# A change to a kernel

A Trainium2 kernel in raw Bass. Each change is traced through the code before it is run; then its result is given, and at the end why.

## The inputs

From the reference program:

~~~python
kernel_name = 'mk_xattn_ffn_d2_seqx_r8_992da3'
~~~

The reference program's inputs, by name, type and shape:

~~~text
x: float32 [128, 64, 128]
ctx_1024: float32 [128, 64, 128]
itok_BxS2_0_2047: int32 [128, 64]
mask_SxS2_bk1: bool [64, 64]
mask_BxS2_bf0: bool [128, 64]
L0_xattn_Wq: float32 [128, 128]
L0_xattn_bq: float32 [128]
L0_xattn_Wk: float32 [128, 128]
L0_xattn_bk: float32 [128]
L0_xattn_Wv: float32 [128, 128]
L0_xattn_bv: float32 [128]
L0_xattn_Wo: float32 [128, 128]
L0_xattn_bo: float32 [128]
L0_ffn_Wg: float32 [128, 8]
L0_ffn_W1: float32 [8, 128, 512]
L0_ffn_W2: float32 [8, 512, 128]
L1_xattn_Wq: float32 [128, 128]
L1_xattn_bq: float32 [128]
L1_xattn_Wk: float32 [128, 128]
L1_xattn_bk: float32 [128]
L1_xattn_Wv: float32 [128, 128]
L1_xattn_bv: float32 [128]
L1_xattn_Wo: float32 [128, 128]
L1_xattn_bo: float32 [128]
L1_ffn_W_fc: float32 [512, 128]
L1_ffn_W_proj: float32 [128, 512]
~~~

## The kernel

This version passes the check below. Parts that the changes do not touch are left out, as marked.

~~~python
from contextlib import ExitStack
import concourse.bass as bass
from concourse import mybir
ALU = mybir.AluOpType
ACT = mybir.ActivationFunctionType
# ... lines 6 to 12 stand in the diff
BATCH, SEQ, DIM = 128, 64, 128
HEADS, HEAD = 16, 8
TOKENS = BATCH * SEQ
TILES = 4
CHUNK = TILES * P
CHUNKS = TOKENS // CHUNK
HALVES = 2 * TILES
HH = HEADS // 2
PAIRS = HEADS // 2
VW = 2 * (HEAD + 1)
EXPERTS, FF = 8, 512
FC = FF // P
# ... lines 25 to 57 stand in the diff
        def sb(name, shape, dt=F32):
            return ctx.enter_context(nc.sbuf_tensor(name, shape, dt))
        def sem(name):
            return ctx.enter_context(nc.semaphore(name))
        bank = [ctx.enter_context(nc.psum_tensor(f"bank{i}", [P, 512], F32)) for i in range(8)]
        x = sb("x", [P, CHUNKS * TILES, DIM])
        ident = sb("ident", [P, P])
        identb = sb("identb", [P, P], BF16)
        head_mask = sb("head_mask", [P, HH])
# ... lines 67 to 73 stand in the diff
        w2 = sb("w2", [P, EXPERTS * FC, DIM])
        w_fc = sb("w_fc", [P, FF])
        w_proj = sb("w_proj", [P, FC, DIM])
        pad_words = sb("pad_words", [P, CHUNKS * TILES, SEQ // 4], U32)
        attn_words = sb("attn_words", [P, SEQ // 4], U32)
        mask_add = sb("mask_add", [P, CHUNKS * TILES, SEQ], BF16)
# ... lines 80 to 87 stand in the diff
        ctxT = sb("ctxT", [P, CHUNK])
        kT = sb("kT", [P, 2 * TILES, SEQ])
        k_masked = [sb(f"k_masked{i}", [P, 2 * TILES, HH, SEQ]) for i in range(2)]
        q_masked = sb("q_masked", [P, TILES, 2, P])
        v_ext = [sb(f"v_ext{i}", [P, TILES * 2, PAIRS, VW]) for i in range(2)]
        row_max = [sb(f"row_max{i}", [P, HH]) for i in range(2)]
        shifted = [sb(f"shifted{i}", [P, HH, SEQ]) for i in range(2)]
        probsT = [sb(f"probsT{i}", [P, 4, P]) for i in range(2)]
        rsum = sb("rsum", [P, HEADS])
        o_norm = sb("o_norm", [P, DIM])
        oT = sb("oT", [P, P])
# ... lines 99 to 103 left out
        gsum = sb("gsum", [P, TILES])
        ssum = sb("ssum", [P, TILES])
        gexp = sb("gexp", [P, TILES, EXPERTS])
# ... lines 107 to 116 stand in the diff
        s_out = [sem(f"s_out{i}") for i in range(2)]
        s_setup = sem("s_setup")
        n_const = 0
        x_d = d["x"].rearrange("(n p) d -> p n d", p=P)
        ctx_d = d["ctx"].rearrange("(n p) d -> p n d", p=P)
        out_d = d["out"].rearrange("(n p) d -> p n d", p=P)
        A = [dict() for _ in range(2)]
# ... lines 124 to 134 stand in the diff
            return [t[:, bass.ds(c * TILES + j, 1), :].rearrange("p a d -> p (a d)") for j in range(TILES)]
        def chunk_of(t, c):
            return t[:, bass.ds(c * TILES, TILES), :]
        @block.sync
        def _(sp):
            def const(dst, src, **how):
                sp.dma_start(dst, src, **how).then_inc(s_const, 16)
            const(ident[:, :], d["ident"])
            const(head_mask[:, :], d["head_mask"])
            sp.dma_start(ctx_in[0][:, :, :], ctx_d[:, 0:TILES, :]).then_inc(A[0]["ctx_in0"], 16)
            sp.dma_start(x[:, 0:TILES, :], x_d[:, 0:TILES, :]).then_inc(s_x[0], 16)
            for l in range(2):
                for i, n in enumerate(("Wq", "Wk", "Wv", "Wo")):
                    const(w_attn[l][:, i, :], d[f"{n}{l}"])
                for i, n in enumerate(("bq", "bk")):
# ... lines 150 to 158 stand in the diff
                m = d["pad_mask"].rearrange("(a n b) k -> a b n k", a=1, b=2)[:, b, :, :]
                const(pad_words[64 * b:64 * b + 64, :, :], m.broadcast_to([64, CHUNKS * TILES, SEQ // 4]))
            const(lower[:, :, :], d["lower"])
# ... lines 162 to 166 left out
            sp.dma_start(ctx_in[1][:, :, :], ctx_d[:, TILES:2 * TILES, :]).then_inc(A[0]["ctx_in1"], 16)
            sp.dma_start(chunk_of(x, 1), chunk_of(x_d, 1)).then_inc(s_x[1], 16)
            with sp.Fori(0, CHUNKS // 2 - 1) as i:
                for p in range(2):
                    c = 2 * i + p
                    sp.wait_ge(s_x[p], 16 * (i + 1))
                    sp.dma_start(chunk_of(x, c + 2), chunk_of(x_d, c + 2)).then_inc(s_x[p], 16)
                    sp.wait_ge(A[0]["ctx_turned"], c + 1)
                    sp.dma_start(ctx_in[p][:, :, :], chunk_of(ctx_d, c + 2)).then_inc(A[0][f"ctx_in{p}"], 16)
            sp.wait_ge(A[0]["ctx_turned"], CHUNKS)
            for p in range(2):
                sp.dma_start(ctx_in[p][:, :, :], chunk_of(ctx_d, p)).then_inc(A[1][f"ctx_in{p}"], 16)
            with sp.Fori(0, CHUNKS // 2 - 1) as i:
                for p in range(2):
                    sp.wait_ge(A[1]["ctx_turned"], 2 * i + p + 1)
                    sp.dma_start(ctx_in[p][:, :, :], chunk_of(ctx_d, 2 * i + p + 2)).then_inc(A[1][f"ctx_in{p}"], 16)
            with sp.Fori(0, CHUNKS // 2) as i:
                for p in range(2):
                    sp.wait_ge(F["out"], 2 * i + p + 1)
# ... lines 186 to 192 stand in the diff
            for p in range(2):
                dve.memset(v_ext[p][:, :, :, :], 0.0)
            dve.drain()
# ... lines 196 to 280 stand in the diff
                dve.wait_ge(M["gate"], c + 1)
                dve.tensor_copy(logits[:, :, :], bank[5][:, 0:TILES * EXPERTS].rearrange("p (j e) -> p j e", j=TILES))
                dve.drain()
# ... lines 284 to 290 left out
                dve.drain()
                t = top[:, :].rearrange("p (j a) -> p j a", a=1).broadcast_to([P, TILES, EXPERTS])
                dve.tensor_tensor(gexp[:, :, :], logits[:, :, :], t, ALU.subtract).then_inc(M["dist"], 1)
# ... lines 294 to 311 left out
                dve.drain()
                r = ssum[:, :].rearrange("p (j a) -> p j a", a=1).broadcast_to([P, TILES, EXPERTS])
                dve.tensor_tensor(comb[:, :, :], comb[:, :, :], r, ALU.mult)
                dve.drain()
            def experts(c, last):
                route(c)
                dve.tensor_copy(acc[:, :, :], chunk_of(x, c))
                for e in range(EXPERTS):
                    dve.drain()
                    dve.wait_ge(M["y"], EXPERTS * c + e + 1)
                    for j in range(TILES):
                        ins = dve.scalar_tensor_tensor(out=acc[:, j, :], in0=bank[6 + e % 2][:, j * P:j * P + P],
                                                       scalar=comb[:, j, e:e + 1], in1=acc[:, j, :],
# ... lines 325 to 379 stand in the diff
                s = A[l]
                def take_ctx(c):
                    act.wait_ge(s["ctx_turned"], c + 1)
                    copy(ctxT[:, :], bank[5][:, :]).then_inc(s["ctx_evac"], 1)
# ... lines 384 to 391 left out
                def mask_k(c, p, heads):
                    if heads[0] == 0:
                        act.wait_ge(s["k_evac"], c + 1)
                    for h in heads:
                        last = act.activation(k_masked[p][:, :, h, :], kT[:, :, :], ACT.Copy,
                                              scale=head_mask[:, h:h + 1])
                    if heads[-1] == HH - 1:
                        last.then_inc(s["k_ready"], 1)
                def take_x(c):
                    act.wait_ge(s["x_turned"], c + 1)
                    copy(xT[:, :], bank[5][:, :]).then_inc(s["x_evac"], 1)
                def take_q(c):
                    act.wait_ge(s["q_made"], c + 1)
                    for b in range(2):
                        for g in range(2):
                            q = slice(64 * b, 64 * b + 64)
                            last = act.activation(
                                q_masked[q, :, g, q],
                                bank[5][q, g * 256:(g + 1) * 256].rearrange("p (j k) -> p j k", j=TILES),
                                ACT.Identity, bias=b_qk[l][q, 0, g:g + 1])
                    last.then_inc(s["q_ready"], 1)
                def exponent(c, u):
# ... lines 414 to 456 stand in the diff
                copy(xT[:, :], bank[4][:, :]).then_inc(s["x_evac"], 1)
            def relu(dst, n, s, slot):
                act.wait_ge(s["hidden"], n + 1)
                act.activation(dst, bank[slot][:, :], ACT.Relu).then_inc(s["relu"], 1)
            def experts(c, last):
                act.wait_ge(M["dist"], c + 1)
                act.activation(gexp[:, :, :], gexp[:, :, :], ACT.Exp).then_inc(M["gexp"], 1)
                for e in range(EXPERTS):
# ... lines 465 to 487 stand in the diff
            pe.wait_ge(s_setup, 1)
            def turn(dst, src, done):
                for j in range(TILES):
                    last = pe.transpose(dst[:, j * P:(j + 1) * P], src[:, j, :], ident[:, :])
                last.then_inc(done, 1)
            def attention(l):
                s = A[l]
                wq, wk, wv, wo = (w_attn[l][:, i, :] for i in range(4))
                def turn_ctx(c, i, p):
                    pe.wait_ge(s[f"ctx_in{p}"], 16 * (i + 1))
                    turn(bank[5], ctx_in[p], s["ctx_turned"])
# ... lines 499 to 506 left out
                def make_k(c):
                    pe.wait_ge(s["ctx_evac"], c + 1)
                    project(bank[6], wk, ctxT, s["k_made"])
# ... lines 510 to 512 left out
                def make_q(c):
                    pe.wait_ge(s["x_evac"], c + 1)
                    project(bank[5], wq, xT, s["q_made"])
                def make_v(c):
                    pe.wait_ge(s["k_evac"], c + 1)
                    w = wv.rearrange("c (h r d) -> c h r d", h=PAIRS, r=2)
                    for a in range(2 * TILES):
                        for h2 in range(2):
                            last = pe.matmul(bank[6][64 * h2:64 * h2 + 64, a * 64:(a + 1) * 64]
                                             .rearrange("p (h d) -> p h d", h=PAIRS),
                                             ctxT[:, a * 64:(a + 1) * 64], w[:, :, h2, :], start=True, stop=True)
                    last.then_inc(s["v_made"], 1)
                def scores(c, p, u):
                    j, g = u // 2, u % 2
                    if u == 0:
                        pe.wait_ge(s["k_ready"], c + 1)
                        pe.wait_ge(s["q_ready"], c + 1)
                    if l == 1:
                        m = mask_add[:, bass.ds(c * TILES + j, 1), :].broadcast_to([P, HH, SEQ])
                        pe.matmul(bank[g][:, :].rearrange("p (h k) -> p h k", h=HH), identb[:, :], m,
                                  start=True, stop=False)
                    pe.matmul(bank[g][:, :], q_masked[:, j, g, :],
                              k_masked[p][:, g * TILES + j, :, :].rearrange("p h k -> p (h k)"),
                              start=(l == 0), stop=True).then_inc(s["scores"], 1)
                def turn_scores(c, u):
                    pe.wait_ge(s["sub"], HALVES * c + u + 1)
                    v = shifted[u % 2][:, :, :].rearrange("p (m r) k -> p m (r k)", r=2)
                    for m in range(4):
                        last = pe.transpose(bank[2 + u % 2][:, m * P:(m + 1) * P], v[:, m, :], ident[:, :])
                    last.then_inc(s["turned"], 1)
                def weigh(c, p, u):
                    j, g = u // 2, u % 2
                    pe.wait_ge(s["exp"], HALVES * c + u + 1)
                    if u == 0:
                        pe.wait_ge(s["v_ready"], c + 1)
                    for m in range(4):
                        h = 4 * g + m
                        last = pe.matmul(bank[4][:, h * 2 * VW:(h + 1) * 2 * VW].rearrange("p (b n) -> p b n", b=2),
                                         probsT[u % 2][:, m, :], v_ext[p][:, 2 * j:2 * j + 2, h, :],
# ... lines 552 to 613 stand in the diff
                for j in range(TILES):
                    last = pe.matmul(bank[5][:, j * EXPERTS:(j + 1) * EXPERTS], xT[:, j * P:(j + 1) * P],
                                     w_gate[:, :], start=True, stop=True)
                last.then_inc(M["gate"], 1)
            def up(c, e, first):
                for f in range(FC):
                    if not (first and e == 0):
                        pe.wait_ge(M["relu"], EXPERTS * FC * c + FC * e + f + 1 - FC)
                    pe.matmul(bank[f][:, :], w1[:, e, f * P:(f + 1) * P], xT[:, :],
                              start=True, stop=True).then_inc(M["hidden"], 1)
            def down(c, e, first):
                if not (first and e < 2):
                    pe.wait_ge(M["added"], EXPERTS * c + e + 1 - 2)
                pe.wait_ge(M["relu"], EXPERTS * FC * c + FC * (e + 1))
# ... lines 628 to 632 left out
            def experts(c, first, last):
# ... lines 634 to 637 left out
                if not last:
                    pe.wait_ge(M["xhat"], c + 2)
# ... lines 640 to 643 left out
            pe.wait_ge(M["xhat"], 1)
# ... lines 645 to 647 left out
            with pe.Fori(1, CHUNKS - 1) as c:
                experts(c, False, False)
# ... lines 650 to 665 stand in the diff
                for j in range(TILES):
                    for f in range(FC):
# ... lines 668 to 682 stand in the diff
           L1_xattn_Wq, L1_xattn_bq, L1_xattn_Wk, L1_xattn_bk, L1_xattn_Wv, L1_xattn_bv, L1_xattn_Wo, L1_xattn_bo,
           L1_ffn_W_fc, L1_ffn_W_proj):
# ... lines 685 to 710 left out
~~~

## The check

Each version is built for the chip and then run in the instruction-level simulator with its race detector on. The run must end, and the outputs must be finite and agree with the reference within bounds. A version can fail by a data race, a semaphore race, a deadlock, NaN or inf, wrong values, a read of memory that it has not written, or a refusal by the build. The simulator fills memory that was never written with NaN and refuses most reads of bytes that still belong to an earlier tile.

## Change 1, to the kernel above

~~~diff
--- before.py
+++ after.py
@@ -6,7 +6,6 @@
 AX = mybir.AxisListType
 F32 = mybir.dt.float32
 BF16 = mybir.dt.bfloat16
-I32 = mybir.dt.int32
 U8 = mybir.dt.uint8
 U32 = mybir.dt.uint32
 P = 128
@@ -25,33 +24,7 @@
 SCALE = HEAD ** -0.5
 EPS = 1e-5
 MASKED = -3.0e38
-MAGIC = 0x5F3759DF
-NEWTON = 4
 STEPS, BETA, THRESHOLD = 5, 0.9, 1.0
-def layer_norm(nc, dve, x_tiles, stats, meanvar, var, guess, tmp, xhat, done):
-    for j in range(TILES):
-        dve.bn_stats(stats[:, j, :], x_tiles[j])
-    dve.drain()
-    for j in range(TILES):
-        dve.bn_aggr(meanvar[:, j, :], stats[:, j, :])
-    dve.drain()
-    dve.tensor_scalar(var[:, :], meanvar[:, :, 1], EPS, None, ALU.add)
-    dve.drain()
-    dve.tensor_scalar(guess[:, :].bitcast(I32), var[:, :].bitcast(I32), 1, None, ALU.logical_shift_right)
-    dve.drain()
-    dve.tensor_scalar(guess[:, :].bitcast(I32), guess[:, :].bitcast(I32), -1.0, float(MAGIC), ALU.mult, ALU.add)
-    dve.drain()
-    for _ in range(NEWTON):
-        dve.tensor_tensor(tmp[:, :], guess[:, :], guess[:, :], ALU.mult)
-        dve.drain()
-        dve.scalar_tensor_tensor(out=tmp[:, :], in0=tmp[:, :], scalar=-0.5, in1=var[:, :], op0=ALU.mult, op1=ALU.mult)
-        dve.drain()
-        dve.scalar_tensor_tensor(out=guess[:, :], in0=tmp[:, :], scalar=1.5, in1=guess[:, :], op0=ALU.add, op1=ALU.mult)
-        dve.drain()
-    for j in range(TILES):
-        last = dve.tensor_scalar(xhat[:, j, :], x_tiles[j], meanvar[:, j, 0:1], guess[:, j:j + 1],
-                                 ALU.subtract, ALU.mult)
-    last.then_inc(done, 1)
 def program(nc, d):
     ctx = ExitStack()
     with ctx:
@@ -67,7 +40,7 @@
         lower = sb("lower", [P, EXPERTS, EXPERTS])
         w_attn = [sb(f"w_attn{l}", [P, 4, DIM]) for l in range(2)]
         b_qk = [sb(f"b_qk{l}", [P, 2, 2]) for l in range(2)]
-        b_v = [sb(f"b_v{l}", [P, PAIRS, HEAD]) for l in range(2)]
+        b_v = [sb(f"b_v{l}", [P, 1]) for l in range(2)]
         b_o = [sb(f"b_o{l}", [P, DIM]) for l in range(2)]
         w_gate = sb("w_gate", [P, EXPERTS])
         w1 = sb("w1", [P, EXPERTS, FF])
@@ -80,8 +53,12 @@
         stats = sb("stats", [P, TILES, 6])
         meanvar = sb("meanvar", [P, TILES, 2])
         var = sb("var", [P, TILES])
-        guess = sb("guess", [P, TILES])
-        ln_tmp = sb("ln_tmp", [P, TILES])
+        eps = sb("eps", [P, TILES])
+        shift = sb("shift", [P, TILES])
+        power = sb("power", [P, TILES])
+        rstd = sb("rstd", [P, TILES])
+        square = sb("square", [P, TILES])
+        x_bias = [sb(f"x_bias{i}", [P, TILES, DIM]) for i in range(2)]
         xhat = sb("xhat", [P, TILES, DIM])
         xT = sb("xT", [P, CHUNK])
         ctx_in = [sb(f"ctx_in{i}", [P, TILES, DIM]) for i in range(2)]
@@ -107,10 +84,10 @@
         comb = sb("comb", [P, TILES, EXPERTS])
         hid = [sb(f"hid{i}", [P, FC, CHUNK]) for i in range(2)]
         acc = sb("acc", [P, TILES, DIM])
-        y_sb = sb("y_sb", [P, CHUNK])
+        y_sb = [sb(f"y_sb{i}", [P, CHUNK]) for i in range(2)]
         mem = sb("mem", [P, CHUNK])
-        neg = sb("neg", [P, CHUNK])
-        spikes = sb("spikes", [P, CHUNK])
+        neg = [sb(f"neg{t}", [P, CHUNK]) for t in range(STEPS)]
+        spikes = [sb(f"spikes{i}", [P, STEPS, CHUNK], BF16) for i in range(2)]
         result = [sb(f"result{i}", [P, TILES, DIM]) for i in range(2)]
         s_const = sem("s_const")
         s_x = [sem(f"s_x{i}") for i in range(2)]
@@ -124,11 +101,11 @@
         for l in range(2):
             for name in ("ctx_in0", "ctx_in1", "ctx_turned", "x_turned", "k_made", "q_made", "v_made", "scores",
                          "turned", "pv", "o_turned", "wo", "ctx_evac", "x_evac", "k_evac", "k_ready", "q_ready",
-                         "exp", "o_evac", "xhat", "sub", "o_norm", "v_ready", "residual"):
+                         "exp", "o_evac", "stats", "rstd", "xhat", "x_bias", "sub", "o_norm", "v_ready", "residual", "bias"):
                 A[l][name] = sem(f"s{l}_{name}")
-        M = {n: sem(f"sm_{n}") for n in ("xhat", "x_turned", "x_evac", "gate", "dist", "gexp", "hidden", "relu",
+        M = {n: sem(f"sm_{n}") for n in ("stats", "rstd", "xhat", "x_turned", "x_evac", "gate", "dist", "gexp", "hidden", "relu",
                                          "y", "added")}
-        F = {n: sem(f"sf_{n}") for n in ("xhat", "x_turned", "x_evac", "hidden", "relu", "square", "y", "y_evac",
+        F = {n: sem(f"sf_{n}") for n in ("stats", "rstd", "xhat", "spikes", "count",  "x_turned", "x_evac", "hidden", "relu", "square", "y", "y_evac",
                                          "out")}
         block = ctx.enter_context(nc.Block())
         def tiles_of(t, c):
@@ -150,9 +127,7 @@
                     for b in range(2):
                         const(b_qk[l][64 * b:64 * b + 64, i, :], d[f"{n}{l}"].rearrange("(g p) -> p g", g=2),
                               allow_slow_non_contiguous=True)
-                for h2 in range(2):
-                    v = d[f"bv{l}"].rearrange("(a h r d) -> a h r d", a=1, h=PAIRS, r=2)[:, :, h2, :]
-                    const(b_v[l][64 * h2:64 * h2 + 64, :, :], v.broadcast_to([64, PAIRS, HEAD]))
+                const(b_v[l][:, :], d[f"bv{l}"].rearrange("(p a) -> p a", a=1))
                 const(b_o[l][:, :], d[f"bo{l}"].rearrange("(a d) -> a d", a=1).broadcast_to([P, DIM]))
             for b in range(2):
                 const(attn_words[64 * b:64 * b + 64, :], d["attn_mask"])
@@ -186,7 +161,7 @@
                     sp.dma_start(chunk_of(out_d, 2 * i + p), result[p][:, :, :]).then_inc(s_out[p], 16)
             for p in range(2):
                 sp.wait_ge(s_out[p], 16 * (CHUNKS // 2))
-        N_CONST = 16 * (2 + 2 * (4 + 4 + 2 + 1) + 4 + 6)
+        N_CONST = 16 * (2 + 2 * (4 + 4 + 1 + 1) + 4 + 6)
         @block.vector
         def _(dve):
             dve.memset(q_masked[:, :, :, :], 0.0)
@@ -196,85 +171,96 @@
             for p in range(2):
                 for h2 in range(2):
                     dve.memset(v_ext[p][64 * h2:64 * h2 + 64, :, :, h2 * (HEAD + 1) + HEAD], 1.0)
-            for l in range(2):
-                dve.memset(rsum[:, 8 * l:8 * l + 8], 0.0).then_inc(A[l]["residual"], 1)
             dve.wait_ge(s_const, N_CONST)
             dve.tensor_copy(identb[:, :], ident[:, :])
             am = attn_words[:, :].bitcast(U8).rearrange("p (a k) -> p a k", a=1).broadcast_to([P, CHUNKS * TILES, SEQ])
             dve.tensor_tensor(mask_add[:, :, :], pad_words[:, :, :].bitcast(U8), am, ALU.max)
             dve.drain()
             dve.tensor_scalar(mask_add[:, :, :], mask_add[:, :, :], MASKED, None, ALU.mult).then_inc(s_setup, 1)
-            def norm_chunk(c, done):
-                layer_norm(nc, dve, tiles_of(x, c), stats, meanvar, var, guess, ln_tmp, xhat, done)
+            def take_stats(c):
+                for j, t in enumerate(tiles_of(x, c)):
+                    dve.bn_stats(stats[:, j, :], t)
+            def mean_var(done):
+                for j in range(TILES):
+                    last = dve.bn_aggr(meanvar[:, j, :], stats[:, j, :])
+                last.then_inc(done, 1)
             def attention(l):
                 s = A[l]
-                def prepare_x(c, i, p):
-                    if l == 0:
-                        dve.wait_ge(s_x[p], 16 * (i + 1))
-                    norm_chunk(c, s["xhat"])
-                def take_v(c, p):
-                    dve.wait_ge(s["v_made"], c + 1)
-                    for h2 in range(2):
-                        q = slice(64 * h2, 64 * h2 + 64)
-                        last = dve.tensor_tensor(
-                            v_ext[p][q, :, :, h2 * (HEAD + 1):h2 * (HEAD + 1) + HEAD],
-                            bank[6][q, :].rearrange("p (a h d) -> p a h d", a=2 * TILES, h=PAIRS),
-                            b_v[l][q, :, :].rearrange("p (a h) d -> p a h d", a=1).broadcast_to(
-                                [64, 2 * TILES, PAIRS, HEAD]), ALU.add)
-                    last.then_inc(s["v_ready"], 1)
-                def shift(c, u):
+                def top_score(c, u):
                     dve.wait_ge(s["scores"], HALVES * c + u + 1)
-                    sc = bank[u % 2][:, :].rearrange("p (h k) -> p h k", h=HH)
-                    dve.tensor_reduce(row_max[u % 2][:, :], sc, AX.X, ALU.max)
-                    dve.drain()
+                    dve.tensor_reduce(row_max[u % 2][:, :], bank[u % 2][:, :].rearrange("p (h k) -> p h k", h=HH),
+                                      AX.X, ALU.max)
+                def mask_top(u):
                     if l == 1:
                         dve.tensor_scalar(row_max[u % 2][:, :], row_max[u % 2][:, :], 4.0, 0.25, ALU.mult, ALU.mult)
                         dve.drain()
+                def shift(u):
                     m = row_max[u % 2][:, :].rearrange("p (h a) -> p h a", a=1).broadcast_to([P, HH, SEQ])
-                    dve.tensor_tensor(shifted[u % 2][:, :, :], sc, m, ALU.subtract).then_inc(s["sub"], 1)
-                def normalise(c, j):
+                    dve.tensor_tensor(shifted[u % 2][:, :, :], bank[u % 2][:, :].rearrange("p (h k) -> p h k", h=HH),
+                                      m, ALU.subtract).then_inc(s["sub"], 1)
+                outputs = bank[4][:, 0:PAIRS * 2 * VW].rearrange("p (h b r d) -> p h b r d", h=PAIRS, b=2, r=2)
+                r = rsum[:, :].rearrange("p (h r) -> p h r", r=2)
+                def invert_sums(c, j):
                     dve.wait_ge(s["pv"], TILES * c + j + 1)
-                    o = bank[4][:, 0:PAIRS * 2 * VW].rearrange("p (h b r d) -> p h b r d", h=PAIRS, b=2, r=2)
-                    r = rsum[:, :].rearrange("p (h r) -> p h r", r=2)
-                    for b in range(2):
-                        q = slice(64 * b, 64 * b + 64)
-                        dve.reciprocal(r[q, :, :], o[q, :, b, :, HEAD])
-                    dve.drain()
+                    dve.reciprocal(r, outputs[:, :, 0, :, HEAD])
+                def normalise():
                     for b in range(2):
                         q = slice(64 * b, 64 * b + 64)
                         last = dve.tensor_tensor(
-                            o_norm[q, :].rearrange("p (h r d) -> p h r d", h=PAIRS, r=2), o[q, :, b, :, 0:HEAD],
+                            o_norm[q, :].rearrange("p (h r d) -> p h r d", h=PAIRS, r=2),
+                            outputs[q, :, b, :, 0:HEAD],
                             r[q, :, :].rearrange("p h (r a) -> p h r a", a=1).broadcast_to([64, PAIRS, 2, HEAD]),
                             ALU.mult)
                     last.then_inc(s["o_norm"], 1)
-                def residual(c):
+                def residual(c, p):
                     dve.wait_ge(s["wo"], c + 1)
-                    xc = chunk_of(x, c)
-                    dve.tensor_tensor(acc[:, :, :], bank[7][:, :].rearrange("p (j d) -> p j d", j=TILES), xc, ALU.add)
+                    dve.wait_ge(s["x_bias"], c + 1)
+                    dve.tensor_tensor(chunk_of(x, c), bank[7][:, :].rearrange("p (j d) -> p j d", j=TILES),
+                                      x_bias[p][:, :, :], ALU.add).then_inc(s["residual"], 1)
+                def chunk(c, i, p, first, last):
+                    top_score(c, 0)
+                    for u in range(HALVES):
+                        before = (u - 4) // 2 if u in (4, 6) else 3 if u == 0 and not first else None
+                        if u == 0 and not first:
+                            invert_sums(c - 1, 3)
+                        if u == 4:
+                            invert_sums(c, 0)
+                        if u == 6:
+                            invert_sums(c, 1)
+                        dve.drain()
+                        mask_top(u)
+                        shift(u)
+                        if before is not None:
+                            normalise()
+                        if u == 2 and not first:
+                            residual(c - 1, 1 - p)
+                        if u == 2 and not last:
+                            if l == 0:
+                                dve.wait_ge(s_x[1 - p], 16 * i)
+                            take_stats(c + 1)
+                        if u == 3 and not last:
+                            mean_var(s["stats"])
+                        if u + 1 < HALVES:
+                            top_score(c, u + 1)
+                    invert_sums(c, 2)
                     dve.drain()
-                    bo = b_o[l][:, :].rearrange("p (a d) -> p a d", a=1).broadcast_to([P, TILES, DIM])
-                    dve.tensor_tensor(xc, acc[:, :, :], bo, ALU.add).then_inc(s["residual"], 1)
-                def chunk(c, i, p, last):
-                    for u in range(HALVES):
-                        shift(c, u)
-                        if u == 1 and not last:
-                            prepare_x(c + 1, i + p, 1 - p)
-                        if u == 4:
-                            normalise(c, 0)
-                        if u == 6:
-                            normalise(c, 1)
-                    normalise(c, 2)
-                    if not last:
-                        take_v(c + 1, 1 - p)
-                    normalise(c, 3)
-                    residual(c)
-                prepare_x(0, 0, 0)
-                take_v(0, 0)
+                    normalise()
+                dve.wait_ge(s["bias"], 1)
+                dve.tensor_tensor(b_o[l][:, :], b_o[l][:, :], bank[7][:, 0:DIM], ALU.add).then_inc(s["bias"], 1)
+                if l == 0:
+                    dve.wait_ge(s_x[0], 16)
+                take_stats(0)
+                dve.drain()
+                mean_var(s["stats"])
+                chunk(0, 1, 0, True, False)
                 with dve.Fori(0, CHUNKS // 2 - 1) as i:
                     for p in range(2):
-                        chunk(2 * i + p, i, p, False)
-                for p in range(2):
-                    chunk(CHUNKS - 2 + p, CHUNKS // 2 - 1, p, p == 1)
+                        chunk(2 * i + 1 + p, i + 2, 1 - p, False, False)
+                chunk(CHUNKS - 1, 0, 1, False, True)
+                invert_sums(CHUNKS - 1, 3)
+                dve.drain()
+                normalise()
+                residual(CHUNKS - 1, 1)
                 dve.drain()
             attention(0)
             def route(c):
@@ -325,55 +311,108 @@
                                                        op0=ALU.mult, op1=ALU.add)
                     ins.then_inc(M["added"], 1)
                     if e == 3 and not last:
-                        norm_chunk(c + 1, M["xhat"])
+                        take_stats(c + 1)
+                        dve.drain()
+                        mean_var(M["stats"])
                 dve.drain()
                 dve.tensor_copy(chunk_of(x, c), acc[:, :, :])
                 dve.drain()
-            norm_chunk(0, M["xhat"])
+            take_stats(0)
+            dve.drain()
+            mean_var(M["stats"])
             with dve.Fori(0, CHUNKS - 1) as c:
                 experts(c, False)
             experts(CHUNKS - 1, True)
             attention(1)
-            def spiking(c, p, last, stored):
-                for f in range(FC):
-                    dve.wait_ge(F["relu"], FC * c + f + 1)
-                    dve.tensor_tensor(hid[p][:, f, :], hid[p][:, f, :], hid[p][:, f, :], ALU.mult)\
-                       .then_inc(F["square"], 1)
-                if not last:
-                    norm_chunk(c + 1, F["xhat"])
-                dve.wait_ge(F["y"], c + 1)
-                dve.tensor_copy(y_sb[:, :], bank[6][:, :])
-                dve.tensor_scalar(neg[:, :], bank[6][:, :], -1.0, None, ALU.mult).then_inc(F["y_evac"], 1)
-                dve.drain()
-                dve.tensor_scalar(spikes[:, :], neg[:, :], -THRESHOLD, None, ALU.is_lt)
-                for _ in range(STEPS - 1):
-                    dve.scalar_tensor_tensor(out=mem[:, :], in0=neg[:, :], scalar=-BETA, in1=y_sb[:, :],
+            def spiking(c, p, last):
+                dve.wait_ge(F["y_evac"], c + 1)
+                for t in range(STEPS - 1):
+                    dve.scalar_tensor_tensor(out=mem[:, :], in0=neg[t][:, :], scalar=-BETA, in1=y_sb[p][:, :],
                                              op0=ALU.mult, op1=ALU.add)
+                    if t == 0 and not last:
+                        take_stats(c + 1)
+                    if t == 1 and not last:
+                        mean_var(F["stats"])
                     dve.drain()
-                    dve.scalar_tensor_tensor(out=neg[:, :], in0=neg[:, :], scalar=-THRESHOLD, in1=mem[:, :],
-                                             op0=ALU.is_lt, op1=ALU.subtract)
-                    dve.drain()
-                    dve.scalar_tensor_tensor(out=spikes[:, :], in0=neg[:, :], scalar=-THRESHOLD, in1=spikes[:, :],
-                                             op0=ALU.is_lt, op1=ALU.add)
-                dve.drain()
+                    dve.scalar_tensor_tensor(out=neg[t + 1][:, :], in0=neg[t][:, :], scalar=-THRESHOLD,
+                                             in1=mem[:, :], op0=ALU.is_lt, op1=ALU.subtract)
+                    dve.tensor_scalar(spikes[p][:, t, :], neg[t][:, :], -THRESHOLD, None, ALU.is_lt)
+                    if t < STEPS - 2:
+                        dve.drain()
+                dve.drain()
+                dve.tensor_scalar(spikes[p][:, STEPS - 1, :], neg[STEPS - 1][:, :], -THRESHOLD, None, ALU.is_lt)\
+                   .then_inc(F["spikes"], 1)
+            def finish(c, p, stored):
+                dve.wait_ge(F["count"], c + 1)
                 if stored is not None:
                     dve.wait_ge(s_out[p], 16 * stored)
                 dve.scalar_tensor_tensor(out=result[p][:, :, :],
-                                         in0=spikes[:, :].rearrange("p (j d) -> p j d", j=TILES),
+                                         in0=bank[5][:, :].rearrange("p (j d) -> p j d", j=TILES),
                                          scalar=1.0 / STEPS, in1=chunk_of(x, c), op0=ALU.mult, op1=ALU.add)\
                    .then_inc(F["out"], 1)
-            norm_chunk(0, F["xhat"])
-            for p in range(2):
-                spiking(p, p, False, None)
+            take_stats(0)
+            dve.drain()
+            mean_var(F["stats"])
+            spiking(0, 0, False)
+            spiking(1, 1, False)
+            finish(0, 0, None)
+            spiking(2, 0, False)
+            finish(1, 1, None)
             with dve.Fori(1, CHUNKS // 2 - 1) as i:
                 for p in range(2):
-                    spiking(2 * i + p, p, False, i)
-            for p in range(2):
-                spiking(CHUNKS - 2 + p, p, p == 1, CHUNKS // 2 - 1)
+                    spiking(2 * i + 1 + p, 1 - p, False)
+                    finish(2 * i + p, p, i)
+            spiking(CHUNKS - 1, 1, True)
+            finish(CHUNKS - 2, 0, CHUNKS // 2 - 1)
+            finish(CHUNKS - 1, 1, CHUNKS // 2 - 1)
+        @block.gpsimd
+        def _(pool):
+            pool.memset(power[:, :], -0.5)
+            pool.memset(eps[:, :], EPS)
+            pool.drain()
+            def layer_norm(c, s):
+                pool.wait_ge(s["stats"], c + 1)
+                pool.tensor_tensor(var[:, :], meanvar[:, :, 1], eps[:, :], ALU.add)
+                pool.drain()
+                pool.tensor_tensor(rstd[:, :], var[:, :], power[:, :], ALU.pow)
+                pool.drain()
+                pool.tensor_tensor(square[:, :], rstd[:, :], rstd[:, :], ALU.mult)
+                pool.drain()
+                pool.tensor_tensor(square[:, :], square[:, :], var[:, :], ALU.mult)
+                pool.drain()
+                pool.tensor_scalar(square[:, :], square[:, :], -0.5, 1.5, ALU.mult, ALU.add)
+                pool.drain()
+                pool.tensor_tensor(rstd[:, :], rstd[:, :], square[:, :], ALU.mult)
+                pool.drain()
+                pool.tensor_tensor(square[:, :], meanvar[:, :, 0], rstd[:, :], ALU.mult)
+                pool.drain()
+                pool.tensor_scalar(shift[:, :], square[:, :], -1.0, None, ALU.mult).then_inc(s["rstd"], 1)
+            def attention(l):
+                s = A[l]
+                def chunk(c, p):
+                    layer_norm(c, s)
+                    bo = b_o[l][:, :].rearrange("p (a d) -> p a d", a=1).broadcast_to([P, TILES, DIM])
+                    pool.tensor_tensor(x_bias[p][:, :, :], chunk_of(x, c), bo, ALU.add).then_inc(s["x_bias"], 1)
+                pool.wait_ge(s["bias"], 2)
+                with pool.Fori(0, CHUNKS // 2) as i:
+                    for p in range(2):
+                        chunk(2 * i + p, p)
+            attention(0)
+            with pool.Fori(0, CHUNKS) as c:
+                layer_norm(c, M)
+            attention(1)
+            with pool.Fori(0, CHUNKS) as c:
+                layer_norm(c, F)
         @block.scalar
         def _(act):
             def copy(dst, src):
                 return act.activation(dst, src, ACT.Copy)
+            def norm(c, s):
+                act.wait_ge(s["rstd"], c + 1)
+                for j, t in enumerate(tiles_of(x, c)):
+                    last = act.activation(xhat[:, j, :], t, ACT.Identity, scale=rstd[:, j:j + 1],
+                                          bias=shift[:, j:j + 1])
+                last.then_inc(s["xhat"], 1)
             act.wait_ge(s_const, N_CONST)
             act.wait_ge(s_setup, 1)
             def attention(l):
@@ -414,43 +453,57 @@
                     act.wait_ge(s["turned"], HALVES * c + u + 1)
                     act.activation(probsT[u % 2][:, :, :], bank[2 + u % 2][:, :].rearrange("p (h q) -> p h q", h=4),
                                    ACT.Exp, scale=SCALE).then_inc(s["exp"], 1)
-                def take_o(c, j):
+                def take_v(c, p):
+                    act.wait_ge(s["v_made"], c + 1)
+                    for h2 in range(2):
+                        q = slice(64 * h2, 64 * h2 + 64)
+                        last = copy(v_ext[p][q, :, :, h2 * (HEAD + 1):h2 * (HEAD + 1) + HEAD],
+                                    bank[6][q, :].rearrange("p (a h d) -> p a h d", a=2 * TILES, h=PAIRS))
+                    last.then_inc(s["v_ready"], 1)
+                def take_o(c, j, b):
                     act.wait_ge(s["o_turned"], TILES * c + j + 1)
-                    copy(oT[:, :], bank[5 + (j == 3)][:, 0:P]).then_inc(s["o_evac"], 1)
-                def chunk(c, p, last):
+                    copy(oT[:, :], bank[b][:, 0:P]).then_inc(s["o_evac"], 1)
+                def chunk(c, p, first, last):
                     exponent(c, 0)
+                    if not first:
+                        take_o(c - 1, 3, 6)
                     exponent(c, 1)
                     if not last:
                         take_ctx(c + 1)
                     exponent(c, 2)
+                    exponent(c, 3)
                     if not last:
+                        norm(c + 1, s)
                         take_k(c + 1)
+                    take_o(c, 0, 5)
+                    if not last:
                         mask_k(c + 1, 1 - p, range(0, HH // 2))
-                    exponent(c, 3)
-                    take_o(c, 0)
-                    if not last:
-                        mask_k(c + 1, 1 - p, range(HH // 2, HH))
                     exponent(c, 4)
                     if not last:
                         take_x(c + 1)
+                        mask_k(c + 1, 1 - p, range(HH // 2, HH))
                     exponent(c, 5)
-                    take_o(c, 1)
+                    if not last:
+                        take_v(c + 1, 1 - p)
+                    take_o(c, 1, 5)
                     exponent(c, 6)
                     if not last:
                         take_q(c + 1)
                     exponent(c, 7)
-                    take_o(c, 2)
-                    take_o(c, 3)
+                    take_o(c, 2, 6)
+                norm(0, s)
                 take_ctx(0)
                 take_k(0)
                 mask_k(0, 0, range(HH))
                 take_x(0)
                 take_q(0)
+                take_v(0, 0)
+                chunk(0, 0, True, False)
                 with act.Fori(0, CHUNKS // 2 - 1) as i:
                     for p in range(2):
-                        chunk(2 * i + p, p, False)
-                for p in range(2):
-                    chunk(CHUNKS - 2 + p, p, p == 1)
+                        chunk(2 * i + 1 + p, 1 - p, False, False)
+                chunk(CHUNKS - 1, 1, False, True)
+                take_o(CHUNKS - 1, 3, 6)
             attention(0)
             def take_x(c, s):
                 act.wait_ge(s["x_turned"], c + 1)
@@ -465,23 +518,49 @@
                     for f in range(FC):
                         relu(hid[e % 2][:, f, :], EXPERTS * FC * c + FC * e + f, M, f)
                 if not last:
+                    norm(c + 1, M)
                     take_x(c + 1, M)
+            norm(0, M)
             take_x(0, M)
             with act.Fori(0, CHUNKS - 1) as c:
                 experts(c, False)
             experts(CHUNKS - 1, True)
             attention(1)
-            def hidden(c, p, last):
+            def hidden(c, p):
                 for f in range(FC):
                     relu(hid[p][:, f, :], FC * c + f, F, f)
-                if not last:
-                    take_x(c + 1, F)
+                for f in range(FC):
+                    if f == 0:
+                        act.wait_ge(F["relu"], FC * (c + 1))
+                    act.activation(hid[p][:, f, :], hid[p][:, f, :], ACT.Square).then_inc(F["square"], 1)
+            def take_y(c, p, first):
+                act.wait_ge(F["y"], c + 1)
+                if not first:
+                    act.wait_ge(F["spikes"], c)
+                copy(y_sb[p][:, :], bank[6][:, :])
+                act.mul(neg[0][:, :], bank[6][:, :], -1.0).then_inc(F["y_evac"], 1)
+            norm(0, F)
             take_x(0, F)
-            with act.Fori(0, CHUNKS // 2 - 1) as i:
+            hidden(0, 0)
+            norm(1, F)
+            take_x(1, F)
+            hidden(1, 1)
+            take_y(0, 0, True)
+            norm(2, F)
+            take_x(2, F)
+            with act.Fori(1, CHUNKS // 2 - 1) as i:
                 for p in range(2):
-                    hidden(2 * i + p, p, False)
-            for p in range(2):
-                hidden(CHUNKS - 2 + p, p, p == 1)
+                    hidden(2 * i + p, p)
+                    take_y(2 * i + p - 1, 1 - p, False)
+                    norm(2 * i + p + 1, F)
+                    take_x(2 * i + p + 1, F)
+            hidden(CHUNKS - 2, 0)
+            take_y(CHUNKS - 3, 1, False)
+            norm(CHUNKS - 1, F)
+            take_x(CHUNKS - 1, F)
+            hidden(CHUNKS - 1, 1)
+            take_y(CHUNKS - 2, 0, False)
+            take_y(CHUNKS - 1, 1, False)
         @block.tensor
         def _(pe):
             pe.wait_ge(s_const, N_CONST)
@@ -552,62 +631,78 @@
                                          start=True, stop=True)
                     if g == 1:
                         last.then_inc(s["pv"], 1)
-                def turn_o(c, j):
+                def turn_o(c, j, b):
                     pe.wait_ge(s["o_norm"], TILES * c + j + 1)
-                    pe.transpose(bank[5 + (j == 3)][:, 0:P], o_norm[:, :], ident[:, :]).then_inc(s["o_turned"], 1)
-                def project_o(c, j):
-                    if j == 0:
-                        pe.wait_ge(s["residual"], c + 1)
+                    pe.transpose(bank[b][:, 0:P], o_norm[:, :], ident[:, :]).then_inc(s["o_turned"], 1)
+                def project_o(c, j, first=False):
+                    if j == 0 and not first:
+                        pe.wait_ge(s["residual"], c)
                     pe.wait_ge(s["o_evac"], TILES * c + j + 1)
                     ins = pe.matmul(bank[7][:, j * P:(j + 1) * P], oT[:, :], wo, start=True, stop=True)
                     if j == TILES - 1:
                         ins.then_inc(s["wo"], 1)
-                def chunk(c, i, p, last):
+                def chunk(c, i, p, first, last):
                     for u in range(HALVES):
-                        scores(c, p, u)
-                        if u >= 1:
-                            turn_scores(c, u - 1)
+                        turn_scores(c, u)
+                        if u < HALVES - 2:
+                            scores(c, p, u + 2)
+                        if u == 0 and not first:
+                            turn_o(c - 1, 3, 6)
+                        if u == 1:
+                            weigh(c, p, 0)
+                            if not first:
+                                project_o(c - 1, 3)
+                            if not last:
+                                turn_ctx(c + 1, i, 1 - p)
+                        if u == 2:
+                            weigh(c, p, 1)
+                        if u == 3:
+                            if not last:
+                                make_k(c + 1)
+                            turn_o(c, 0, 5)
+                            weigh(c, p, 2)
                         if u == 4:
-                            turn_o(c, 0)
-                        if u == 6:
-                            pe.wait_ge(s["x_evac"], c + 2) if not last else None
-                            turn_o(c, 1)
-                        if u >= 2:
-                            weigh(c, p, u - 2)
-                        if u == 2 and not last:
-                            turn_ctx(c + 1, i + p, 1 - p)
-                        if u == 3 and not last:
-                            make_k(c + 1)
-                        if u == 5:
-                            project_o(c, 0)
+                            project_o(c, 0, first)
                             if not last:
                                 turn_x(c + 1)
+                            weigh(c, p, 3)
+                        if u == 5:
+                            if not last:
+                                make_v(c + 1)
+                                pe.wait_ge(s["x_evac"], c + 2)
+                            turn_o(c, 1, 5)
+                            weigh(c, p, 4)
+                        if u == 6:
+                            project_o(c, 1)
+                            if not last:
+                                make_q(c + 1)
+                            weigh(c, p, 5)
                         if u == 7:
-                            project_o(c, 1)
-                    if not last:
-                        make_q(c + 1)
-                    turn_scores(c, HALVES - 1)
-                    if not last:
-                        make_v(c + 1)
-                        pe.wait_ge(s["q_ready"], c + 2)
-                    turn_o(c, 2)
-                    weigh(c, p, HALVES - 2)
-                    weigh(c, p, HALVES - 1)
-                    project_o(c, 2)
-                    if not last:
-                        pe.wait_ge(s["v_ready"], c + 2)
-                    turn_o(c, 3)
-                    project_o(c, 3)
+                            if not last:
+                                scores(c + 1, 1 - p, 0)
+                                pe.wait_ge(s["v_ready"], c + 2)
+                            turn_o(c, 2, 6)
+                            weigh(c, p, 6)
+                            if not last:
+                                scores(c + 1, 1 - p, 1)
+                            project_o(c, 2)
+                            weigh(c, p, 7)
+                pe.matmul(bank[7][:, 0:DIM], b_v[l][:, :].broadcast_to([P, P]), wo, start=True, stop=True)\
+                  .then_inc(s["bias"], 1)
                 turn_ctx(0, 0, 0)
                 make_k(0)
                 turn_x(0)
                 make_q(0)
                 make_v(0)
+                scores(0, 0, 0)
+                scores(0, 0, 1)
+                chunk(0, 0, 0, True, False)
                 with pe.Fori(0, CHUNKS // 2 - 1) as i:
                     for p in range(2):
-                        chunk(2 * i + p, i, p, False)
-                for p in range(2):
-                    chunk(CHUNKS - 2 + p, CHUNKS // 2 - 1, p, p == 1)
+                        chunk(2 * i + 1 + p, i + 1, 1 - p, False, False)
+                chunk(CHUNKS - 1, 0, 1, False, True)
+                turn_o(CHUNKS - 1, 3, 6)
+                project_o(CHUNKS - 1, 3)
             attention(0)
             def gate(c):
                 pe.wait_ge(M["x_evac"], c + 1)
@@ -650,16 +745,17 @@
             experts(CHUNKS - 1, False, True)
             pe.wait_ge(M["added"], EXPERTS * CHUNKS)
             attention(1)
-            def spiking(c, p, first, last):
+            def spiking_up(c, first):
                 pe.wait_ge(F["x_evac"], c + 1)
                 for f in range(FC):
                     if not first:
                         pe.wait_ge(F["relu"], FC * c + f + 1 - FC)
                     pe.matmul(bank[f][:, :], w_fc[:, f * P:(f + 1) * P], xT[:, :],
                               start=True, stop=True).then_inc(F["hidden"], 1)
-                if not last:
-                    pe.wait_ge(F["xhat"], c + 2)
-                    turn(bank[4], xhat, F["x_turned"])
+            def spiking_turn(c):
+                pe.wait_ge(F["xhat"], c + 1)
+                turn(bank[4], xhat, F["x_turned"])
+            def spiking_down(c, p, first):
                 if not first:
                     pe.wait_ge(F["y_evac"], c)
                 pe.wait_ge(F["square"], FC * (c + 1))
@@ -668,15 +764,37 @@
                         ins = pe.matmul(bank[6][:, j * P:(j + 1) * P], hid[p][:, f, j * P:(j + 1) * P],
                                         w_proj[:, f, :], start=(f == 0), stop=(f == FC - 1))
                 ins.then_inc(F["y"], 1)
-            pe.wait_ge(F["xhat"], 1)
-            turn(bank[4], xhat, F["x_turned"])
-            for p in range(2):
-                spiking(p, p, p == 0, False)
+            def count(c, p, first):
+                if not first:
+                    pe.wait_ge(F["out"], c)
+                pe.wait_ge(F["spikes"], c + 1)
+                for t in range(STEPS):
+                    ins = pe.matmul(bank[5][:, :], identb[:, :], spikes[p][:, t, :], start=(t == 0),
+                                    stop=(t == STEPS - 1))
+                ins.then_inc(F["count"], 1)
+            pe.wait_ge(A[1]["residual"], CHUNKS)
+            spiking_turn(0)
+            spiking_up(0, True)
+            spiking_turn(1)
+            spiking_up(1, False)
+            spiking_down(0, 0, True)
+            spiking_turn(2)
+            spiking_up(2, False)
+            spiking_down(1, 1, False)
+            count(0, 0, True)
+            spiking_turn(3)
             with pe.Fori(1, CHUNKS // 2 - 1) as i:
                 for p in range(2):
-                    spiking(2 * i + p, p, False, False)
-            for p in range(2):
-                spiking(CHUNKS - 2 + p, p, False, p == 1)
+                    spiking_up(2 * i + 1 + p, False)
+                    spiking_down(2 * i + p, p, False)
+                    count(2 * i + p - 1, 1 - p, False)
+                    spiking_turn(2 * i + p + 2)
+            spiking_up(CHUNKS - 1, False)
+            spiking_down(CHUNKS - 2, 0, False)
+            count(CHUNKS - 3, 1, False)
+            spiking_down(CHUNKS - 1, 1, False)
+            count(CHUNKS - 2, 0, False)
+            count(CHUNKS - 1, 1, False)
 def kernel(x, ctx_1024, itok_BxS2_0_2047, mask_SxS2_bk1, mask_BxS2_bf0,
            L0_xattn_Wq, L0_xattn_bq, L0_xattn_Wk, L0_xattn_bk, L0_xattn_Wv, L0_xattn_bv, L0_xattn_Wo, L0_xattn_bo,
            L0_ffn_Wg, L0_ffn_W1, L0_ffn_W2,
~~~

### Trace

1. Hunks in order.
 - I32 and `layer_norm` on vector removed; the statistics stay on vector, `rstd`/`shift` move to a new gpsimd block, `xhat` moves to scalar.
 - `b_v` becomes [P,1], `N_CONST` changes; `bv` is folded into `b_o` by a matmul into bank 7.
 - New buffers: `eps`, `shift`, `power`, `rstd`, `square`, `x_bias[2]`, `y_sb[2]`, `neg[5]`, `spikes[2]` in bf16.
 - New semaphores: stats, rstd, x_bias, bias, spikes, count.
 - Vector attention is software-pipelined (banks 0, 1, 4, 7); scalar takes `take_v` and `norm`; tensor `chunk` is reordered (banks 0-7).
 - The spiking stage is split over vector, scalar and tensor, counting spikes in bank 5.

2. Space. Per partition, growth is x_bias 4096, y_sb +2048, neg +8192, and spikes 2×5×512×2 = 10240 against 2048. That is about 22 KiB.
 - Fixed: x 16·4·128·4 = 32768, w1 16384, w2 16384, pad_words 4096, mask_add 8192, k_masked 2·8·8·64·4 = 32768, hid 16384, v_ext 2·8·8·18·4 = 9216, w_attn 4096, shifted 4096, probsT 4096, q_masked 4096, result 4096, ctx_in 4096.
 - Then w_fc and w_proj 4096, kT/xT/ctxT/xhat/acc/mem about 12288, x_bias 4096, y_sb 4096, neg 10240, spikes 10240, small items about 8 KiB. The sum is near 214000 bytes, or 209 KiB, so it needs exact bytes.

3. Exact sum. x 32768; ident 512; identb 256; head_mask 32; lower 256; w_attn 4096; b_qk 2·16 = 32; b_v 8; b_o 1024; w_gate 32; w1 8·512·4 = 16384; w2 32·128·4 = 16384; w_fc 2048; w_proj 2048; pad_words 64·16·4 = 4096; attn_words 64; mask_add 64·64·2 = 8192. Running total 88232.
 - stats 96, meanvar 32, six [P,4] buffers 96, x_bias 4096, xhat 2048, xT 2048, ctx_in 4096, ctxT 2048, kT 2048, k_masked: 8·8·64·4 = 16384 each, 32768. Subtotal 49376, running 137608.
 - q_masked 4·2·128·4 = 4096; v_ext 8·8·18·4 = 4608 each, 9216; row_max 64; shifted 4096; probsT 4096; rsum 64; o_norm 512; oT 512. Subtotal 22656, running 160264.
 - Lines 99-103 are unseen (router buffers such as `logits`, `top`, 2320 bytes in all); gsum, ssum 32; gexp, comb 256; hid 16384; acc 2048; y_sb 4096; mem 2048; neg 10240; spikes 10240; result 4096. Subtotal 49440, running 209704.
 - The limit is at about 208 KiB. About 3,100 remain, and the five router buffers fit. The space closes, narrowly.

4. Constants. Per layer: 4 weights, 4 `b_qk`, 1 `b_v`, 1 `b_o`; before it was two `b_v` DMAs. `N_CONST` changes 2 to 1, in step. `b_v` loads 128 floats to 128 partitions, `(p a)` with contiguous last dimension 1.

5. Bias fold. Tensor does `b_v.broadcast_to([P,P])` as lhsT with `wo`, so every row of bank 7 is bv@Wo. Adding bv after normalisation equals adding bv@Wo because the weights sum to one.
 - Vector waits `s["bias"]` ≥ 1 and increments to 2; gpsimd waits for 2. Is the wait at 1 ambiguous? Only tensor can make it 1, as vector's increment follows that wait.
 - Next bank 7 write: `project_o(0,0,first)` with no residual wait, but behind `o_evac`, which comes after `o_norm`, which vector issues after the bias add. Is completion ordered? The vector queue is strict FIFO and drains lie between; `o_norm` increments follow them.
 - For l=1, bank 7 was last read by `experts`, and tensor waits `M["added"]` for `EXPERTS * CHUNKS`. For l=0 nothing is earlier.

6. Vector loop indices. `chunk(c,i,p)` at u=2 waits `s_x[1-p]` ≥ 16·i for c+1. c=0: i=1, p=0, s_x[1] ≥ 16, chunk 1. Loop i=0, p=0: c=1, parity 1, i+2=2, s_x[0] ≥ 32, chunk 2. p=1: c=2, parity 0, s_x[1] ≥ 32, chunk 3. Last loop i=6: c=14, s_x[1] ≥ 128, chunk 15. All correct.
 - Sync's x prefetch waits `s_x[p]` at 16(i+1) before the next increment, so no counts mix.

7. Reuse of `stats`, `meanvar`, `rstd`. `take_stats(c+1)` at u=2, drain at u=3, `mean_var` after `shift(3)`. `meanvar` overwritten for c+2 while gpsimd still reads it for c+1? Vector's u=3 of c+1 follows `scores(c+1,..)`, which needs `q_ready` c+2, after `x_evac`, after `xhat` c+2, after `rstd` c+2. `shift` is gpsimd's last instruction. Its increment covers all eight cores' own completion, and drains stand between. Closed.
 - `rstd`/`shift` overwritten by gpsimd for c+2: it needs stats c+2 from vector, itself after `xhat` for c+1. Closed.
 - `xhat` overwritten by `norm(c+1)`: prior readers are `turn_x(c)`, and scalar has waited `x_turned` in `take_x(c)`. Closed.

8. gpsimd x_bias. `x_bias[p]` for chunk c+2 overwrites c's, read by `residual(c)`. gpsimd's c+2 follows stats c+2, issued at u=3 of chunk c+1, whereas `residual(c)` runs at u=2 of chunk c+1, ahead on vector with the drain at u=3 between. Closed.
 - gpsimd reads x chunk c before `residual(c)` writes it, gated by `x_bias` ≥ c+1. Scalar's `norm(c)` reads x too; it precedes q and scores of c. Closed.
 - gpsimd reads x after the DMA through `stats`. `pow` has both tensor inputs in SBUF; fp32, var positive. The Newton step then refines. The Trainium skill does not say whether gpsimd takes `pow`.

9. `residual` between layers. The next stage `take_stats(0)` of `M` follows drain. Scalar's `norm(0, M)` is gated by `rstd`. In F, `spiking_turn(0)` writes bank 4 after `F["xhat"]`. gpsimd's M loop needs M stats. Layer 1 `x_bias` after layer 0: the new `attention` waits for bias 2 on A[1]. Closed.

10. Scores banks. `scores(c,p,u+2)` overwrites bank u%2 after `turn_scores(c,u)` waited `sub` for u; `top_score` and `shift` of u precede `sub`. At u=7, `scores(c+1,0)` overwrites bank 0 after sub of u=6 (turn_scores(6)). `scores(c+1,1)` overwrites bank 1 after turn_scores(7). Closed.
 - `q_masked` is single-buffered: `take_q(c+1)` rewrites it after `q_made`, from `make_q` at u=6 of tensor. Scores(c,7) is issued at u=5, before it; matmuls complete in order. Closed.
 - `k_masked[1-p]`: scores of c-1 all precede `make_k(c+1)`; `kT`: scores(c,0) waited `k_ready` c+1 before `make_k(c+1)`. Closed.

11. Turned-scores banks 2/3. `turn_scores(c,u)` overwrites bank 2+u%2, read by exponent u-2. Tensor waited `exp` u-2 in `weigh(u-2)`. Order: u=1 runs `weigh(0)`, u=2 `weigh(1)`, u=3 `weigh(2)`. turn(2) after weigh(0), turn(3) after weigh(1). Next chunk's turn(0) follows weigh(7). Closed.
 - `probsT[u%2]`: exponent u+2 waits `turned` u+2, issued after weigh(u). Closed. `shifted` u+2 by vector waits scores u+2, issued after turn_scores(u). Closed.

12. Bank 4. `weigh` of pair j+1 overwrites outputs while `normalise(j)` reads? Before weigh(2) tensor runs `turn_o(c,0,5)`, waiting `o_norm` of j=0. weigh(4) follows turn_o(1); weigh(6) follows turn_o(2); weigh(c+1,0) at u=1 follows turn_o(c,3,6) at u=0. Closed.
 - Is there deadlock? turn_o(0) at u=3 needs vector's normalise(0) at u=4, which needs scores(4) (issued u=2), turn(3) precedes; pv 0 at weigh(1), u=2. Vector u=4 needs scores 4 and pv 0. Closed. turn_o(1) at tensor u=5 needs vector u=6: scores 6 issued u=4, pv from weigh(3) at u=4. turn_o(2) at u=7 needs `invert_sums(c,2)` after u=7: scores 7 issued u=5, pv from weigh(5) at u=6. turn_o(3) at next u=0 needs vector u=0: `scores(c+1,0)` issued at u=7. Good.

13. Bank 4 in `invert_sums`: `outputs[:, :, 0, :, HEAD]` is used for both halves. Does b=1 hold the sum for rows 64-127? `v_ext` covers 2j and 2j+1 with rows split by `h2`; keys of a pair sit on partitions as (r,k), r the head parity. VW columns: `h2*(HEAD+1)+HEAD` is ones. The sum over keys does not depend on batch b, since the ones are identical for both a values. b=0's sum holds for all rows. `o_norm` uses proper b. Correct, and each ones column is never overwritten by `take_v`, which writes 0:HEAD.

14. `rsum` and `o_norm` reuse. The reciprocal of j+1 follows the drained normalise(j)? At u=0 non-first, invert(3), drain, normalise; the preceding normalise(2) ends the prior chunk, then `top_score` and invert(3) without drain. Does that overwrite `rsum` while normalise(2) reads? It waits `pv` for j=3, from weigh(7), which follows turn_o(2) waiting `o_norm` 2. Closed. `o_norm` rewritten after pv of the next pair, after the transpose. Closed.
 - `row_max` and `shift(0)` follow drain. `mask_top` contains its drain only when l=1; for l=0 the main drain serves.

15. Bank 5 and 6 order. Bank 5: ctx(c+1) at u=1; prior use `make_q(c)`, whose `q_ready` was awaited by scores(c,0). turn_o(0) at u=3 follows make_k, which waited `ctx_evac`. turn_x at u=4 follows project_o(0), waiting `o_evac`. turn_o(1) follows the `x_evac` wait. make_q follows project_o(1). Closed.
 - Bank 6: turn_o(c-1,3,6) at u=0, its project at u=1 waits `o_evac`; make_k at u=3; make_v at u=5 waits `k_evac`; turn_o(2,6) waits `v_ready`; project_o(2) waits `o_evac` before the chunk ends. Closed.
 - `v_ext[1-p]` written by take_v(c+1): weigh(c-1,7) preceded make_v(c+1). `oT`: take_o(j+1) waits `o_turned` j+1; project_o(j) is issued earlier: project_o(2) at u=7 before turn_o(3). Closed.
 - ctxT overwritten by take_ctx(c+1): make_v(c) precedes turn_ctx. xT: make_q(c) precedes turn_x.

16. Scalar order against tensor. Scalar: exp0, o3, exp1, ctx, exp2, exp3, norm, k, o0, mask, exp4, x, mask, exp5, v, o1, exp6, q, exp7, o2. Tensor: make_k at u=3 comes after turn_scores(3); turn_o(0) after it; weigh(2) needs exp 2; fine. take_k needs make_k, then o0. exp4 needs turn(4) after weigh(2). x at u=4. exp5 turn(5) after weigh(3). take_v from u=5; then o1 at u=5, whose vector u=6 needs no later scalar step. exp6, q at u=6, exp7: turn(7) at u=7 precedes scores(c+1,0). scores needs `k_ready`, `q_ready`: scalar reaches q before exp7. `norm(c+1)` needs vector u=3 and gpsimd. Scalar never waits on something behind it.
 - project_o(c,0) waits residual c: vector's residual(c-1) at u=2, needing wo from project_o(c-1,3) at tensor u=1. Closed. The printed tensor `turn_x(c)` itself lies in left-out lines and waits there are unseen.

17. turn_ctx semaphores: c=0 passes (0,0); chunk(0,0,..) loads 1 with i=0, `ctx_in1` ≥ 16; loop i=0: c=1 loads 2 with i+1=1, `ctx_in0` ≥ 32; c=2 loads 3, `ctx_in1` ≥ 32. Closed.

18. MoE stage. Scalar `norm(c+1, M)` after experts(c) relus; vector stats at e=3; tensor waits `M["xhat"]` c+2 and its position is unseen, unchanged. Previously xhat came after e=3; now it comes after all eight relu sets. If tensor's turn waits `xhat` before up of the last expert, a deadlock would follow; lines 634-643 hide it. The wait printed after unseen lines, at the chunk's tail, is consistent with scalar's unchanged `take_x(c+1, M)` after all relus.

19. Spiking. Scalar squares `hid[p]` after its own relu wait `F["relu"]` ≥ FC(c+1). Tensor `spiking_up` waits relu c·4+f+1-4. hid[p] overwritten for c+2: relu waits hidden, issued by up(c+2), which precedes down(c+1) but follows down(c) on tensor. Order: down(0), turn 2, up 2. Closed.
 - bank 6: down(c) waits `y_evac` c. y_sb[p], neg[0]: take_y(c) waits spikes c, so spiking(c-1) is done, including neg[0] reads. Closed.
 - `spikes[p]` for c+2 overwrites count(c)'s input: vector runs finish(c), waiting count, after spiking(c+1) and before spiking(c+2). Closed. bank 5: count waits `out` c.
 - xT: norm/take_x(c+1) after up(c): scalar waits x_turned, issued after up(c). bank 4: spiking_turn(c+1) follows up(c), which waited x_evac. Closed.

20. Spiking vector drains. `mem` at t+1 is written after the drain. At t=3 no inner drain, then the drain before the last `is_lt`. neg[t+1] read after drain at next t. mean_var at t=1 follows the t=0 drains. Loop: spiking(2i+1+p), finish(2i+p): i=1: 3/2, 4/3; i=6: 13/12, 14/13. Then spiking 15, finish 14, 15. `stored`=i: chunk 2 needs s_out[0] ≥ 16. Closed. Stats: spiking(c) issues c+1; scalar norm(2) needs spiking(0), after take_y(0). Loop: norm(2i+p+1) after take_y(2i+p-1). Closed. Tensor turn(3) needs norm(3): scalar i=1,p=0, after hidden(2) and take_y(1); up(2), down(1) precede. count(0) needs spiking(0). Closed.
 - neg sign: neg=-y, mem=β·prev+y, neg'=(reset)-mem, as before; five spikes are exact in bf16, sum exact in fp32, `identb` bf16 with bf16.
 - PSUM banks 5, 4 entering F: `A[1]["residual"]` ≥ CHUNKS covers attention's reads, since `residual(15)` follows normalise. Scalar's take_o finished first.

21. Weighing. Every moved read traced has a line that orders it. The riskiest accesses are `rsum` reuse at chunk edges, closed by `dve.wait_ge(s["pv"], TILES * c + j + 1)`, and gpsimd's `pow`, whose legality no page states. Space is tight with under 1 KiB left. The forecast is a pass.

Verdict before the run: it passes the check (chance of passing: 77 in 100).

### Result

The version deadlocked.

~~~text
DeadlockException: Deadlock detected!
simulate(): machine quiescent with 31 timeline(s) still parked — deadlock:
  core 0 I-1318: parked on SemWait { wait: SyncWait { sync_type: semaphore, id: 185, ant_name: Some("sf_y_evac"), wait_mode: sem_ge_imm, wait_value: Some(1), wait_reg: None }, receive_overhead_ns: 7 }
  core 0 I-1768: parked on SemWait { wait: SyncWait { sync_type: semaphore, id: 174, ant_name: Some("sf_stats"), wait_mode: sem_ge_reg, wait_value: None, wait_reg: Some("Pool_tmp_1765") }, receive_overhead_ns: 35 }
  core 0 I-2751: parked on SemWait { wait: SyncWait { sync_type: semaphore, id: 175, ant_name: Some("sf_rstd"), wait_mode: sem_ge_imm, wait_value: Some(2), wait_reg: None }, receive_overhead_ns: 8 }
[cut]
~~~

## Trying a fix

Three parked lines are shown before the message is cut. `sf_y_evac` at 1 is the vector wait in `spiking(0, 0, False)`. `sf_rstd` at 2 is the scalar wait in `norm(1, F)`, and `sf_stats` is gpsimd's register wait in `layer_norm(c, F)`, likely for count 2. The second `sf_stats` increment stands inside `spiking(0)`, behind `y_evac`; `take_y(0)` stands behind `norm(1, F)`. The ring is closed. The change's `take_stats(c + 1)` set it off. Every later chunk repeats it: `norm(c + 1)` precedes `take_y(c)`, but its statistics follow that evacuation. Statistics can run two chunks ahead: chunk 1 before `spiking(0)`, after `xhat` 1 has released `meanvar`, `rstd` and `shift`, then c + 2 inside. This keeps the tensor and scalar pipelines; chunk 14 must leave the loop, as chunk 16 does not exist.

~~~diff
--- before.py
+++ after.py
@@ -331,5 +331,5 @@
                                              op0=ALU.mult, op1=ALU.add)
                     if t == 0 and not last:
-                        take_stats(c + 1)
+                        take_stats(c + 2)
                     if t == 1 and not last:
                         mean_var(F["stats"])
@@ -354,4 +354,8 @@
             dve.drain()
             mean_var(F["stats"])
+            dve.wait_ge(F["xhat"], 1)
+            take_stats(1)
+            dve.drain()
+            mean_var(F["stats"])
             spiking(0, 0, False)
             spiking(1, 1, False)
@@ -359,8 +363,12 @@
             spiking(2, 0, False)
             finish(1, 1, None)
-            with dve.Fori(1, CHUNKS // 2 - 1) as i:
+            with dve.Fori(1, CHUNKS // 2 - 2) as i:
                 for p in range(2):
                     spiking(2 * i + 1 + p, 1 - p, False)
                     finish(2 * i + p, p, i)
+            spiking(CHUNKS - 3, 1, False)
+            finish(CHUNKS - 4, 0, CHUNKS // 2 - 2)
+            spiking(CHUNKS - 2, 0, True)
+            finish(CHUNKS - 3, 1, CHUNKS // 2 - 2)
             spiking(CHUNKS - 1, 1, True)
             finish(CHUNKS - 2, 0, CHUNKS // 2 - 1)
~~~

`norm(c + 1)` now needs statistics from `spiking(c - 1)`, whose `take_y(c - 1)` precedes it. Two initial increments and chunks 0 to 13 make 16, matching gpsimd. Before reuse, `y_evac` c + 1 follows `down(c)`, which follows `xhat` c + 2, so `meanvar`, `rstd` and `shift` are free. The peeled calls keep every finish and its `s_out` count. No space is added. The remaining risk is a race or wrong value in the spiking stage that the deadlock hid. Chance of passing: 88 in 100.

The patched version passed the check.

The run confirms that the stage no longer deadlocks and agrees with the reference; it was not run on a chip. The patch cures the fault and keeps the split over engines. It orders slightly more than it must: `take_stats(1)` also waits for `xhat` 1, though a drain would protect `stats` and only `mean_var` needs that wait. No hunk was tested alone, so the need for the `xhat` wait is argued from the code.

## Why change 1 failed

The rule comes from the code and the message: an engine parked at a wait does not reach its later instructions, so an increment behind that wait cannot feed anything the wait depends on. Before the change, vector did the whole `layer_norm`, and `norm_chunk(c + 1, F["xhat"])` stood ahead of `dve.wait_ge(F["y"], c + 1)`. Vector also evacuated `y` itself.

A chip would hang too: the Trainium skill's page on debugging hangs names unsatisfiable semaphore waits as a cause (not run).

The trace in hindsight. Step 20 went wrong. It says "spiking(c) issues c+1; scalar norm(2) needs spiking(0), after take_y(0)". By its own first clause, chunk 2's statistics come from `spiking(1)`, so `norm(2, F)` needs `take_y(1)`, which is printed after it.

The first instance, `norm(1, F)`, was never tested. Setting scalar's printed prologue beside the `y_evac` wait at the head of `spiking` shows the cycle on the first trip.

The loop claim "norm(2i+p+1) after take_y(2i+p-1)" states the order correctly but draws the wrong comfort. With i=1, p=0, `norm(3)` needs `spiking(2)` and thus `take_y(2)`, which comes only at p=1. The closure of turn(3) in the same step rests on that error. In the patched version the same claim does suffice, because `spiking(2i+p-1)` supplies those statistics.

Step 21's "Every moved read traced has a line that orders it" missed that ordering lines can themselves form a cycle.

To carry over. When a stage is split over engines with a software pipeline, write for each chunk which trip produces its input and check that every wait ahead of that trip can be met, starting with the prologue. Here the producer's lead of one chunk was one too short for a consumer that had moved ahead.
